# A change to a kernel

A Trainium2 kernel in raw Bass. Each change is traced through the code before it is run; then its result is given, and at the end why.

## The inputs

The reference program's inputs, by name, type and shape:

~~~text
L0_attn_x: float32 [8, 512, 128]
L0_attn_Wq: float32 [128, 128]
L0_attn_Wk: float32 [128, 128]
L0_attn_Wv: float32 [128, 128]
L0_ffn_gate_w: float32 [32, 128]
L0_ffn_e_bias: float32 [32]
L0_ffn_up_w: float32 [32, 64, 128]
L0_ffn_down_w: float32 [32, 128, 64]
L0_ffn_shared_up_w: float32 [256, 128]
L0_ffn_shared_down_w: float32 [128, 256]
~~~

## The kernel

This version passes the check below. Parts that the changes do not touch are left out, as marked.

~~~python
from contextlib import ExitStack
import concourse.bass as bass
import numpy as np
from concourse import mybir
F32 = mybir.dt.float32
F32R = mybir.dt.float32r
ALU = mybir.AluOpType
ACT = mybir.ActivationFunctionType
AXX = mybir.AxisListType.X
P = 128
B, T, D = 8, 512, 128
TT = T // P
NT = B * TT
H, HD = 16, 8
QUAD = 4
NQ = H // QUAD
NE, EI = 32, 64
SI = 256
NG, GE = 8, 4
TOPG, TOPK = 4, 6
ROUTED_SCALE = 2.5
SLICES = NE * EI // P
EPS = P // EI
NSH = SI // P
PARTS = 3
VW = 32
LOW, MARK = -3.0e38, 3.0e38
EPS_LN = 1e-5
TWO_ONES = np.array([0x3F803F80], np.uint32).view(np.float32)[0]
UNITS = B * SLICES
STEPS = B * NQ
COPIES = 4
ROWS = COPIES * HD
SC_ROWS = ROWS + 1
ST_ROWS = ROWS + 3
SIDE = 64
TILES = TT * QUAD
GATES = 4
RING = 2
RELUS = 4
STORES = 8
LOADS = 4
MAXES = 2
LAG = 2
AHEAD = 12
FIRST_AHEAD = 8
SC_HEAD = (1, 0, 3, 2)
SC_AT = {}
def place_scores():
    at = TILES + FIRST_AHEAD
    for u in range(UNITS):
        due = min(TILES * (u // TT + 1) + AHEAD + (u % TT + 1) * QUAD, TILES * STEPS)
        left = max(0, due - at)
        if u < TT:
            left = min(left, QUAD + 1)
        for h in range(QUAD):
            n = -(-left // (QUAD - h))
            SC_AT[u, h] = list(range(at, at + n))
            at += n
            left -= n
    assert at == TILES * STEPS
place_scores()
def build(nc, x, wqT, wkT, wvT, gateT, e_bias, upT, down, shared_upT, shared_down, rope, ident_d,
          expert_rows, head_rows, out):
    ctx = ExitStack()
    with ctx:
        def sb(name, shape, dt=F32):
            return ctx.enter_context(nc.sbuf_tensor(name, shape, dt))
        def sem(name):
            return ctx.enter_context(nc.semaphore(name))
        q_dram = nc.dram_tensor("q_stack", (H, COPIES, HD, B * T), F32).ap()
        k_dram = nc.dram_tensor("k_stack", (H, COPIES, HD, B * T), F32).ap()
        gate_dram = nc.dram_tensor("gate_rows", (B * NE, T), F32).ap()
# ... lines 74 to 79 left out
        ident = sb("ident", [P, P])
        gate_at = sb("gate_at", [P, RING, GATES, T])
        x_in = gate_at[:].rearrange("p r g t -> p (r g t)").rearrange("p (n d) -> p n d", d=D)
        stats = sb("stats", [P, NT, 6]); mv = sb("mv", [P, NT, 2])
        ln = sb("ln", [P, 4, NT])
        qk32 = sb("qk32", [P, 2, B * T])
        stacks = sb("stacks", [P, NQ, 2, 2, T], F32R)
        qk_parts = sb("qk_parts", [P, 2, 2, T], F32R)
        x_res = sb("x_res", [P, TT, D])
        v_aug = sb("v_aug", [P, 2, TT, H, VW])
        probs = sb("probs", [P, 2, QUAD, T])
        xn = probs[:].rearrange("p a h t -> p (a h t)").rearrange("p (t d) -> p t d", d=D)
        relu = sb("relu", [P, RELUS, T])
# ... lines 93 to 95 left out
        gates = sb("gates", [P, TT, NE])
        gT = sb("gT", [NE, T])
        att_sb = sb("att_sb", [P, T])
        rec = sb("rec", [P, TT * QUAD])
        att_y = sb("att_y", [P, TT, NQ, QUAD * HD])
        y = sb("y", [P, 2, T])
        nmax = sb("nmax", [P, 2, TILES])
        n_parts = sb("n_parts", [P, 2, 2, 2 * TT], F32R)
        m_parts = sb("m_parts", [2 * TILES, P], F32R)
        sig = sb("sig", [P, NT, NE])
        sc = sb("sc", [P, TT, NE]); tmp = sb("tmp", [P, TT, NE])
        pair = sb("pair", [P, 6, TT, NG])
        gsc = sb("gsc", [P, TT, NG + TOPG]); gtop = sb("gtop", [P, TT, 8])
        gmark = sb("gmark", [P, TT, NG + TOPG])
        msk = sb("msk", [P, TT, NE + 2]); etop = sb("etop", [P, TT, 8]); emark = sb("emark", [P, TT, NE + 2])
        wsum = sb("wsum", [P, 2, TT])
        bank = [ctx.enter_context(nc.psum_tensor(n, [P, 512], F32))
                for n in ("sc0", "sc1", "st0", "st1", "pv", "upb", "tr", "acc")]
        qk_b = (bank[4], bank[7])
        sc_b, st_b, pv_b, up_b, tr_b, acc_b = bank[0:2], bank[2:4], bank[4], bank[5], bank[6], bank[7]
        x_ld = [sem(f"x_ld{i}") for i in range(B)]
        id_ld = sem("id_ld"); w_ld = sem("w_ld"); w2_ld = sem("w2_ld"); x_res_ld = sem("x_res_ld")
        st_ld = [sem(f"st_ld{j}") for j in range(NQ)]
        m_ld = [sem(f"m_ld{j}") for j in range(NQ)]
        gate_ld = [sem(f"gate_ld{i}") for i in range(RING)]
        stored = sem("stored"); gate_stored = sem("gate_stored"); y_stored = sem("y_stored")
        set_ready = sem("set_ready")
        link = sem("link"); var_ready = sem("var_ready"); std_ready = sem("std_ready"); inv_ready = sem("inv_ready")
        xn_ready = sem("xn_ready"); xn_pool = sem("xn_pool"); xnT_psum = sem("xnT_psum"); xnT_ready = sem("xnT_ready")
        lg_psum = sem("lg_psum"); lgT_ready = sem("lgT_ready"); logit_ready = sem("logit_ready"); sig_ready = sem("sig_ready")
        route_step = sem("route_step"); gates_ready = sem("gates_ready"); gT_ready = sem("gT_ready")
        proj_ready = sem("proj_ready"); qk32_ready = sem("qk32_ready")
        hi_ready = sem("hi_ready"); lo_ready = sem("lo_ready")
        s_done = sem("s_done"); s_read = sem("s_read")
        n_hi = sem("n_hi"); n_lo = sem("n_lo"); m_turned = sem("m_turned"); m_ready = sem("m_ready")
        t_done = sem("t_done"); probs_ready = sem("probs_ready")
        pv_done = sem("pv_done"); att_ready = sem("att_ready"); att_turned = sem("att_turned")
        rec_ready = sem("rec_ready"); atty_ready = sem("atty_ready")
        v_done = sem("v_done"); v_ready = sem("v_ready")
        gate_turned = sem("gate_turned")
        up_done = sem("up_done"); relu_ready = sem("relu_ready")
        gated_ready = sem("gated_ready"); g_ready = sem("g_ready")
        sh_done = sem("sh_done"); sh_relu = sem("sh_relu"); sh_ready = sem("sh_ready")
        down_done = sem("down_done"); shdown_done = sem("shdown_done")
        sum_ready = sem("sum_ready"); y_ready = sem("y_ready")
        V_UNIT, SH_UNIT, GATE_UNIT = 3, (7, 11), 12
        MAX_KT, ATT_KT = 1, 2
        CUT_SLOT = 0
        SHDOWN_UNIT = (4, 5)
        SQUARE_UNIT = (8, 13)
        SPLIT_UNIT = (5, 6, 7, 8)
        SUM_UNIT, Y_UNIT = 2, 4
        DVE_LN, POOL_LN = (0, 1, 2), (3, 4, 5, 6, 7)
        LN_GROUPS = (slice(0, TT), slice(TT, NT // 2), slice(NT // 2, NT))
        LOGITS = ((0,), (1, 2, 3), (4, 5, 6, 7))
        NW1 = 5
        ROUTE_AT = (0, 2, 5, 7, 9, 11, 13, 15, 18, 20)
        ROUTE_PIECES, ROUTE_STEPS = len(ROUTE_AT) - 1, ROUTE_AT[-1]
        PRELUDE = [("warm", 32), ("x", 0), ("warm", 6), ("q", 0), ("k", 0), ("logits", 0), ("warm", 36), ("x", 1),
                   ("warm", 6), ("q", 1), ("k", 1), ("x", 2), ("x", 3), ("q", 2), ("k", 2), ("warm", 20),
                   ("std", 2), ("sig", 0)]
        BESIDE = [("q", 3), ("k", 3), ("logits", 1), ("x", 4), ("logits_out", 1), ("q", 4), ("k", 4), ("v", 0),
                  ("x", 5), ("shared", 0), ("q", 5), ("shared", 1), ("k", 5), ("gate", 0)]
        BEHIND = [("x", 6), ("q", 6), ("k", 6), ("x", 7), ("logits", 2), ("q", 7), ("k", 7), ("logits_out", 2)]
        ROUTE_FROM = 2
        Q_COPIES, K_COPIES = ((0, 1), (2, 3)), ((0, 2), (1, 3))
        def head_at(i):
            h = SC_HEAD[i % QUAD]
            return h % 2, h // 2, i // QUAD
        def turn_b(i):
            return up_b if i in (0, 2) else tr_b
        def max_column(i):
            side, pr, qt = head_at(i)
            return side * (2 * TT) + pr * TT + qt
        def wait(eng, semaphore, count):
            if count > 0:
                eng.wait_ge(semaphore, count)
        block = ctx.enter_context(nc.Block())
        @block.sync
        def _(sp):
            def load_x(i):
                sp.dma_start(x_in[:, i * TT:(i + 1) * TT, :],
                             x[i * T:(i + 1) * T, :].rearrange("(t p) d -> p t d", p=P)).then_inc(x_ld[i], 16)
            def store_parts(b):
                t_at = slice(b * T, (b + 1) * T)
                for w, dram, copies in ((0, q_dram, Q_COPIES), (1, k_dram, K_COPIES))[:2 if b else 1]:
                    for part, ready in ((0, hi_ready), (1, lo_ready)):
                        sp.wait_ge(ready, b * 2 + w + 1)
                        for c in copies[part]:
                            sp.dma_start(dram[:, c, :, t_at], qk_parts[:, w, part, :].bitcast(F32)
                                         ).then_inc(stored, 16)
            def load_stack(b, j):
                t_at = slice(b * T, (b + 1) * T)
                sp.wait_ge(stored, (b + 1) * (STORES * 16))
                for w, dram in ((0, q_dram), (1, k_dram)):
                    rows = dram[j * QUAD:(j + 1) * QUAD, :, :, t_at].rearrange("(r e) c d t -> e (c d) r t", e=2)
                    for e in range(2):
                        sp.dma_start(stacks[e * SIDE:e * SIDE + ROWS, j, w, :, :].bitcast(F32), rows[e]
                                     ).then_inc(st_ld[j], 16)
            def load_max(s):
                sp.wait_ge(m_ready, s + 1)
                for e in range(2):
                    row = e * SIDE + SC_ROWS
                    sp.dma_start(stacks[row:row + 2, s % NQ, 0, :, :].rearrange("o r (q t) -> o (r q) t", t=P)
                                 .bitcast(F32), m_parts[e * TILES:(e + 1) * TILES, :].bitcast(F32)
                                 ).then_inc(m_ld[s % NQ], 16)
            def store_gates(b):
                sp.wait_ge(gT_ready, b + 1)
                sp.dma_start(gate_dram[b * NE:(b + 1) * NE, :], gT[:]).then_inc(gate_stored, 16)
            def load_gates(group):
                b, j = group // NQ, group % NQ
                if j == 0:
                    sp.wait_ge(gate_stored, (b + 1) * 16)
                wait(sp, g_ready, (group - RING + 1) * GATES)
                for e in range(EPS):
                    sp.dma_start(gate_at[e * EI:(e + 1) * EI, group % RING, :, :],
                                 gate_dram[b * NE:(b + 1) * NE, :].rearrange("(j n e) t -> j e n t", n=GATES, e=EPS)[j, e]
                                 .partition_broadcast(EI)).then_inc(gate_ld[group % RING], 16)
            def load_residual(b):
                wait(sp, sum_ready, b)
                sp.dma_start(x_res[:], x[b * T:(b + 1) * T, :].rearrange("(t p) d -> p t d", p=P)
                             ).then_inc(x_res_ld, 16)
            def store_y(b):
                sp.wait_ge(y_ready, b + 1)
                sp.dma_start(out[b * T:(b + 1) * T, :].rearrange("(t p) d -> p t d", p=P),
                             y[:, 1, :].rearrange("p (t d) -> p t d", d=D)).then_inc(y_stored, 16)
# ... lines 222 to 246 left out
            for s in range(STEPS):
# ... lines 248 to 258 left out
                if b + 1 < B:
                    sp.wait_ge(t_done, (s + 1) * TILES)
                    load_stack(b + 1, j)
            store_y(B - 1)
            sp.wait_ge(y_stored, B * 16)
        @block.gpsimd
        def _(pool):
            def set_rows(quads):
                for e in range(2):
                    at = slice(e * SIDE + ROWS, (e + 1) * SIDE)
                    for w in range(2):
                        last = nc.gpsimd.memset(stacks[at, quads, w].bitcast(F32), float(w))
                last.then_inc(set_ready, 1)
            def set_v(i, count):
                nc.gpsimd.memset(v_aug[:, i], 0.0).then_inc(set_ready, 1)
                pool.wait_ge(set_ready, count)
                nc.gpsimd.memset(v_aug[:, i, :, :, HD:HD + 1], 1.0).then_inc(set_ready, 1)
            def split(b, k):
                w, part = k // 2, k % 2
                src = qk32[:, w, b * T:(b + 1) * T]
                if part == 0:
                    pool.wait_ge(qk32_ready, (b - 1) * 2 + w + 1)
                    pool.wait_ge(stored, b * (STORES * 16))
                    nc.gpsimd.tensor_copy(qk_parts[:, w, 0, :], src).then_inc(hi_ready, 1)
                else:
                    pool.wait_ge(hi_ready, b * 2 + w + 1)
                    nc.gpsimd.tensor_tensor(qk_parts[:, w, 1, :], src, qk_parts[:, w, 0, :].bitcast(F32),
                                            ALU.subtract).then_inc(lo_ready, 1)
            def square(b, i):
                pool.wait_ge(sh_relu, b * NSH + i + 1)
                nc.gpsimd.tensor_tensor(sh[:, i, :], sh[:, i, :], sh[:, i, :], ALU.mult).then_inc(sh_ready, 1)
            def gating(u):
                group = u // GATES
                pool.wait_ge(relu_ready, u + 1)
                if u % GATES == 0:
                    pool.wait_ge(gate_ld[group % RING], (group // RING + 1) * (EPS * 16))
                nc.gpsimd.tensor_tensor(gated[:, u % 2, :], gate_at[:, group % RING, u % GATES, :],
                                        relu[:, u % RELUS, :], ALU.mult).then_inc(gated_ready, 1)
                wait(pool, down_done, u - 1)
                pool.wait_ge(gated_ready, u + 1)
                nc.gpsimd.tensor_tensor(g[:, u % 2, :], gated[:, u % 2, :], relu[:, u % RELUS, :],
                                        ALU.mult).then_inc(g_ready, 1)
            def finish(b):
                pool.wait_ge(sum_ready, b + 1)
                pool.wait_ge(atty_ready, (b + 1) * NQ)
                wait(pool, y_stored, b * 16)
                nc.gpsimd.tensor_tensor(y[:, 1, :], y[:, 0, :], att_y[:].rearrange("p t j c -> p (t j c)"),
                                        ALU.add).then_inc(y_ready, 1)
            set_rows(slice(0, 2))
            pool.wait_ge(set_ready, 1)
            pool.wait_ge(xn_ready, 1)
            set_v(0, 2)
            for i in POOL_LN:
                pool.wait_ge(inv_ready, 1 if i < B // 2 else 2)
                for t in range(i * TT, (i + 1) * TT):
                    last = nc.gpsimd.tensor_scalar(xn[:, t, :], x_in[:, t, :], mv[:, t, 0:1], ln[:, 1, t:t + 1],
                                                   ALU.subtract, ALU.mult)
                last.then_inc(xn_pool, 1)
            pool.wait_ge(xn_pool, len(POOL_LN))
            set_rows(slice(2, 4))
            pool.wait_ge(set_ready, 4)
            for k in range(4):
                split(1, k)
            set_v(1, 5)
            for i in range(NSH):
                square(0, i)
            for u in range(UNITS):
                b, n = u // SLICES, u % SLICES
                gating(u)
                if n in SPLIT_UNIT and b + 2 < B:
# ... lines 329 to 335 left out
        def _(act):
            def std(i):
                act.wait_ge(var_ready, i + 1)
                nc.scalar.activation(ln[:, 1, LN_GROUPS[i]], ln[:, 0, LN_GROUPS[i]], ACT.Sqrt).then_inc(std_ready, 1)
            def rotate(i, w):
                act.wait_ge(proj_ready, i * 2 + w + 1)
                scale = fac[:, i * 2 + w:i * 2 + w + 1]
                if i == 0:
                    nc.scalar.activation(qk_parts[:, w, 0, :], qk_b[w][:], ACT.Copy, scale=scale
                                         ).then_inc(hi_ready, 1)
                else:
                    nc.scalar.activation(qk32[:, w, i * T:(i + 1) * T], qk_b[w][:], ACT.Copy, scale=scale
                                         ).then_inc(qk32_ready, 1)
            def store_first_k(part):
                act.wait_ge((hi_ready, lo_ready)[part], 2)
                for c in K_COPIES[part]:
                    act.dma_start(k_dram[:, c, :, 0:T], qk_parts[:, 1, part, :].bitcast(F32)).then_inc(stored, 16)
            def router_scores(i):
                act.wait_ge(logit_ready, i + 1)
                batches = LOGITS[i]
                tiles = slice(batches[0] * TT, (batches[-1] + 1) * TT)
                n = len(batches)
                nc.scalar.activation(sig[:, tiles, :].rearrange("p (b t) e -> p t b e", t=TT),
                                     st_b[i > 0][:, 0:TT * n * NE].rearrange("p (t b e) -> p t b e", t=TT, b=n),
                                     ACT.Sigmoid).then_inc(sig_ready, 1)
            def logits_evac(i):
                act.wait_ge(lg_psum, i)
                rows = len(LOGITS[i]) * NE
                nc.scalar.activation(gated[0:rows, i - 1, :], st_b[0][0:rows, :], ACT.Copy).then_inc(lgT_ready, 1)
            def v_out(b):
                act.wait_ge(v_done, b + 1)
                if b < 2:
                    act.wait_ge(set_ready, (3, 6)[b])
                wait(act, pv_done, (b - 1) * SLICES)
                src = (tr_b if b else up_b)[:]
                nc.scalar.activation(v_aug[:, b % 2, :, :, 0:HD],
                                     src.rearrange("p (t h d) -> p t h d", t=TT, h=H),
                                     ACT.Copy).then_inc(v_ready, 1)
            def shared_relu(b, i):
                act.wait_ge(sh_done, b * NSH + i + 1)
                wait(act, shdown_done, (b - 1) * NSH + i + 1)
                nc.scalar.activation(sh[:, i, :], (tr_b if b else up_b)[:], ACT.Relu).then_inc(sh_relu, 1)
            def max_rows(s):
                act.wait_ge(m_turned, s + 1)
                if s:
                    act.wait_ge(m_ld[(s - 1) % NQ], ((s - 1) // NQ + 1) * (MAXES * 16))
                nc.scalar.activation(m_parts[:], tr_b[0:2 * TILES, 0:P], ACT.Copy).then_inc(m_ready, 1)
            def gate_out(b):
                act.wait_ge(gate_turned, b + 1)
                wait(act, gate_stored, b * 16)
                nc.scalar.activation(gT[:, :], tr_b[0:NE, :], ACT.Copy).then_inc(gT_ready, 1)
            def exponent(u, h):
                act.wait_ge(t_done, u * QUAD + h + 1)
                if h == 0:
                    wait(act, pv_done, u - 1)
                nc.scalar.activation(probs[:, u % 2, h, :], st_b[h % 2][:], ACT.Exp).then_inc(probs_ready, 1)
            def relu_out(u):
                act.wait_ge(up_done, u + 1)
                wait(act, g_ready, u - RELUS + 1)
                nc.scalar.activation(relu[:, u % RELUS, :], up_b[:], ACT.Relu).then_inc(relu_ready, 1)
            def att_evac(q):
                act.wait_ge(pv_done, (q + 1) * TT)
                wait(act, att_turned, q)
                nc.scalar.activation(att_sb[:], pv_b[:], ACT.Copy).then_inc(att_ready, 1)
            std(0)
            act.wait_ge(w_ld, NW1 * 16)
            for kind, i in PRELUDE + BESIDE + [("max", 0)] + BEHIND:
                if kind == "x":
# ... lines 404 to 424 left out
                elif kind == "v":
                    v_out(0)
                elif kind == "shared":
                    shared_relu(0, i)
            for u in range(UNITS):
                b, n, kt, q = u // SLICES, u % SLICES, u % TT, u // TT
                exponent(u, 0)
                exponent(u, 1)
                if u:
                    relu_out(u - 1)
                exponent(u, 2)
                exponent(u, 3)
                if kt == 0 and q:
                    att_evac(q - 1)
                if kt == MAX_KT and q + 1 < STEPS:
                    max_rows(q + 1)
                if b + 1 < B:
                    if n == V_UNIT:
# ... lines 443 to 450 left out
        def _(dve):
            done = [0]
            def then(ins):
                done[0] += 1
                ins.then_inc(link, 1)
                dve.wait_ge(link, done[0])
            def stats_of(tiles):
                for t in range(tiles.start, tiles.stop):
                    if t % TT == 0:
                        dve.wait_ge(x_ld[t // TT], 16)
                    last = nc.vector.bn_stats(stats[:, t, :], x_in[:, t, :])
                then(last)
                for t in range(tiles.start, tiles.stop):
                    last = nc.vector.bn_aggr(mv[:, t, :], stats[:, t, :])
                then(last)
                nc.vector.tensor_scalar_add(ln[:, 0, tiles], mv[:, tiles, 1], EPS_LN).then_inc(var_ready, 1)
            def invert(i):
                tiles = LN_GROUPS[i]
                dve.wait_ge(std_ready, i + 1)
                l4 = [ln[:, k, tiles] for k in range(4)]
                then(nc.vector.reciprocal(l4[2], l4[1]))
                then(nc.vector.tensor_tensor(l4[3], l4[0], l4[2], ALU.mult))
                then(nc.vector.tensor_tensor(l4[2], l4[3], l4[1], ALU.add))
                then(nc.vector.tensor_scalar(l4[3], l4[2], 0.5, None, ALU.mult))
                return nc.vector.reciprocal(l4[1], l4[3])
            def normalise(i):
                for t in range(i * TT, (i + 1) * TT):
                    last = nc.vector.tensor_scalar(xn[:, t, :], x_in[:, t, :], mv[:, t, 0:1], ln[:, 1, t:t + 1],
                                                   ALU.subtract, ALU.mult)
                last.then_inc(xn_ready, 1)
            def first_low(w):
                dve.wait_ge(hi_ready, w + 1)
                nc.vector.scalar_tensor_tensor(qk_parts[:, w, 1, :], qk_b[w][:], fac[:, w:w + 1],
                                               qk_parts[:, w, 0, :].bitcast(F32), ALU.mult, ALU.subtract
                                               ).then_inc(lo_ready, 1)
            def route(b, piece):
                count = [ROUTE_AT[piece]]
                def then(ins):
                    count[0] += 1
                    ins.then_inc(route_step, 1)
                    dve.wait_ge(route_step, b * ROUTE_STEPS + count[0])
# ... lines 492 to 538 left out
                elif piece == 8:
                    then(nc.vector.reciprocal(wsum[:, 0, :], wsum[:, 1, :]))
                    then(nc.vector.tensor_scalar(wsum[:, 1, :], wsum[:, 0, :], ROUTED_SCALE, None, ALU.mult))
                    wait(dve, gate_turned, b)
                    nc.vector.tensor_tensor(gates[:], tmp[:],
                                            wsum[:, 1, :].unsqueeze(2).to_broadcast([P, TT, NE]), ALU.mult
                                            ).then_inc(gates_ready, 1)
                assert count[0] == ROUTE_AT[piece + 1]
            def row_max(tile):
                s, i = tile // TILES, tile % TILES
                dve.wait_ge(s_done, tile + 1)
                if i == 0:
                    wait(dve, n_lo, s - 1)
                at = max_column(i)
                nc.vector.tensor_reduce(out=nmax[:, s % 2, at:at + 1], in_=sc_b[i % 2][:],
                                        op=ALU.max, axis=AXX, negate=True).then_inc(s_read, 1)
            def cut_max(s):
                dve.wait_ge(s_read, (s + 1) * TILES)
                wait(dve, m_turned, s)
                src = nmax[:, s % 2, :].rearrange("p (e c) -> p e c", e=2)
                nc.vector.tensor_copy(n_parts[:, :, 0, :], src).then_inc(n_hi, 1)
                dve.wait_ge(n_hi, s + 1)
                nc.vector.tensor_tensor(n_parts[:, :, 1, :], src, n_parts[:, :, 0, :].bitcast(F32), ALU.subtract
                                        ).then_inc(n_lo, 1)
            def att_out(q):
                j = q % NQ
                dve.wait_ge(att_turned, q + 1)
                if j == 0:
                    wait(dve, y_ready, q // NQ)
                a4 = tr_b[:].rearrange("p (n c) -> p n c", c=VW)
                nc.vector.reciprocal(rec[:].unsqueeze(2), a4[:, :, HD:HD + 1]).then_inc(rec_ready, 1)
                dve.wait_ge(rec_ready, q + 1)
                nc.vector.tensor_tensor(att_y[:, :, j, :].rearrange("p t (h d) -> p t h d", d=HD),
                                        a4[:, :, 0:HD].rearrange("p (t h) d -> p t h d", h=QUAD),
                                        rec[:].rearrange("p (t h) -> p t h", h=QUAD).unsqueeze(3)
                                        .to_broadcast([P, TT, QUAD, HD]), ALU.mult).then_inc(atty_ready, 1)
            def add_residual(b):
                dve.wait_ge(x_res_ld, (b + 1) * 16)
                dve.wait_ge(down_done, (b + 1) * SLICES)
                wait(dve, y_ready, b)
                nc.vector.tensor_tensor(y[:, 0, :], acc_b[:], x_res[:].rearrange("p t d -> p (t d)"),
                                        ALU.add).then_inc(sum_ready, 1)
            nc.vector.memset(gsc[:, :, NG:], LOW)
            nc.vector.memset(msk[:, :, NE:], LOW)
            stats_of(LN_GROUPS[0])
            then(invert(0))
            normalise(0)
            stats_of(LN_GROUPS[1])
            first_low(0)
            first_low(1)
            then(invert(1))
# ... lines 590 to 619 left out
        def _(pe):
            def transpose_x(i):
                if i in DVE_LN:
                    pe.wait_ge(xn_ready, DVE_LN.index(i) + 1)
                else:
                    pe.wait_ge(xn_pool, POOL_LN.index(i) + 1)
                if i >= 2:
                    pe.wait_ge(xnT_ready, i - 1 if i < 4 else i)
                if i == 6:
                    pe.wait_ge(m_ready, 1)
                for t in range(TT):
                    last = nc.tensor.transpose(turn_b(i)[:, t * P:(t + 1) * P], xn[:, i * TT + t, :], ident[:])
                last.then_inc(xnT_psum, 1)
            def project(i, w):
                pe.wait_ge(xnT_ready, i + 1)
                if i == 1:
                    pe.wait_ge(lo_ready, w + 1)
                elif i:
                    pe.wait_ge(qk32_ready, (i - 2) * 2 + w + 1)
                nc.tensor.matmul(qk_b[w][:], (wq, wk)[w][:], xnT[:, i * T:(i + 1) * T],
                                 start=True, stop=True).then_inc(proj_ready, 1)
            def warm(n):
                for _ in range(n):
                    nc.tensor.transpose(sc_b[0][:, 0:P], ident[:], ident[:])
# ... lines 644 to 659 left out
            def logits_transpose(i):
                pe.wait_ge(lgT_ready, i)
                if i > 1:
                    pe.wait_ge(sig_ready, i)
                rows = len(LOGITS[i]) * NE
                for t in range(TT):
                    m = nc.tensor.transpose(st_b[1][:, t * rows:(t + 1) * rows], gated[0:rows, i - 1, t * P:(t + 1) * P],
                                            ident[0:rows, 0:rows])
                m.then_inc(logit_ready, 1)
            def make_v(b):
                for t in range(TT):
                    m = nc.tensor.matmul((tr_b if b else up_b)[:, t * P:(t + 1) * P],
                                         xnT[:, b * T + t * P:b * T + (t + 1) * P], wv[:], start=True, stop=True)
                m.then_inc(v_done, 1)
            def shared_up(b, i):
                nc.tensor.matmul((tr_b if b else up_b)[:], sup[:, i * P:(i + 1) * P], xnT[:, b * T:(b + 1) * T],
                                 start=True, stop=True).then_inc(sh_done, 1)
            def gate_transpose(b):
                pe.wait_ge(gates_ready, b + 1)
                for t in range(TT):
                    m = nc.tensor.transpose(tr_b[0:NE, t * P:(t + 1) * P], gates[:, t, :], ident[:])
                m.then_inc(gate_turned, 1)
            def max_transpose(s):
                pe.wait_ge(n_lo, s + 1)
                nc.tensor.transpose(tr_b[0:2 * TILES, 0:P],
                                    n_parts[:].rearrange("p e k c -> p (e k c)").bitcast(F32), ident[:]
                                    ).then_inc(m_turned, 1)
            def att_transpose(q):
                pe.wait_ge(att_ready, q + 1)
                for t in range(TT):
                    m = nc.tensor.transpose(tr_b[:, t * P:(t + 1) * P], att_sb[:, t * P:(t + 1) * P], ident[:])
                m.then_inc(att_turned, 1)
            def score(tile):
                s, i = tile // TILES, tile % TILES
                side, pr, qt = head_at(i)
                rows = slice(side * SIDE, side * SIDE + SC_ROWS)
                if i == 0:
                    pe.wait_ge(st_ld[s % NQ], (s // NQ + 1) * (LOADS * 16))
                    if s in (0, 2):
                        pe.wait_ge(set_ready, (1, 4)[s // 2])
                wait(pe, s_read, tile - 1)
                nc.tensor.matmul(sc_b[i % 2][:], stacks[rows, s % NQ, 0, pr, qt * P:(qt + 1) * P],
                                 stacks[rows, s % NQ, 1, pr, :], start=True, stop=True).then_inc(s_done, 1)
            def weights_product(u, h):
                j, kt = u // TT % NQ, u % TT
                side, pr = h % 2, h // 2
                rows = slice(side * SIDE, side * SIDE + ST_ROWS)
                if kt == 0 and h == 0:
                    pe.wait_ge(m_ld[j], (u // SLICES + 1) * (MAXES * 16))
                wait(pe, probs_ready, u * QUAD + h - 1)
                nc.tensor.matmul(st_b[h % 2][:], stacks[rows, j, 1, pr, kt * P:(kt + 1) * P],
                                 stacks[rows, j, 0, pr, :], start=True, stop=True).then_inc(t_done, 1)
            def pv(u):
                b, j, kt = u // SLICES, u // TT % NQ, u % TT
                if u % SLICES == 0:
                    pe.wait_ge(v_ready, b + 1)
                pe.wait_ge(probs_ready, (u + 1) * QUAD)
                if kt == 0:
                    wait(pe, att_ready, u // TT)
                for h in range(QUAD):
                    m = nc.tensor.matmul(pv_b[h * VW:(h + 1) * VW, :], v_aug[:, b % 2, kt, j * QUAD + h, :],
                                         probs[:, u % 2, h, :], start=kt == 0, stop=kt == TT - 1)
                m.then_inc(pv_done, 1)
            def down_slice(src, weights, first, end):
                for t in range(TT):
                    m = nc.tensor.matmul(acc_b[:, t * P:(t + 1) * P], src[:, t * P:(t + 1) * P], weights,
                                         start=first and t == 0, stop=end, skip_group_check=True)
                return m
            def expert_down(u):
                b, n = u // SLICES, u % SLICES
                pe.wait_ge(g_ready, u + 1)
                if n == 0:
                    wait(pe, sum_ready, b)
                down_slice(g[:, u % 2, :], dn[:, n, :], n == 0, n == SLICES - 1).then_inc(down_done, 1)
            def shared_down(b, i):
                pe.wait_ge(sh_ready, b * NSH + i + 1)
                down_slice(sh[:, i, :], sdn[:, i, :], False, False).then_inc(shdown_done, 1)
            def expert_up(u):
                b, n = u // SLICES, u % SLICES
                wait(pe, relu_ready, u)
                nc.tensor.matmul(up_b[:], up[:, n * P:(n + 1) * P], xnT[:, b * T:(b + 1) * T],
                                 start=True, stop=True).then_inc(up_done, 1)
            def prelude(kind, i):
                if kind == "x":
# ... lines 744 to 781 left out
            pe.wait_ge(qk32_ready, 2 * (B - 1))
            pe.wait_ge(sig_ready, len(LOGITS))
            pe.wait_ge(w2_ld, 5 * 16)
            pe.wait_ge(sh_relu, NSH)
            for u in range(UNITS):
                b, n, kt, q = u // SLICES, u % SLICES, u % TT, u // TT
                for h in range(QUAD):
                    weights_product(u, h)
                    for tile in SC_AT[u, h]:
                        score(tile)
                    if h == 1 and u:
                        pv(u - 1)
                if kt == MAX_KT and q + 1 < STEPS:
                    if q == 0:
                        pe.wait_ge(m_ready, 1)
                    elif n == 1 or b + 1 == B:
                        wait(pe, atty_ready, q - 1)
                    elif n == 5:
                        pe.wait_ge(v_ready, b + 2)
# ... lines 801 to 805 left out
                if kt == ATT_KT and q:
                    if q < STEPS - 1:
                        pe.wait_ge(m_ready, q + 2)
                    else:
                        pe.wait_ge(atty_ready, q - 1)
                    att_transpose(q - 1)
                if b + 1 < B:
                    if n == V_UNIT:
                        wait(pe, atty_ready, q)
                        if b == 0:
                            pe.wait_ge(m_ready, 2)
                        make_v(b + 1)
                    if n in SH_UNIT:
                        pe.wait_ge(atty_ready, q)
                        shared_up(b + 1, SH_UNIT.index(n))
                    if n == GATE_UNIT:
                        pe.wait_ge(sh_relu, (b + 2) * NSH)
                        gate_transpose(b + 1)
                if n in SHDOWN_UNIT:
                    shared_down(b, SHDOWN_UNIT.index(n))
                if u >= LAG:
                    expert_down(u - LAG)
                expert_up(u)
            pv(UNITS - 1)
            for u in range(UNITS - LAG, UNITS):
                expert_down(u)
            pe.wait_ge(atty_ready, STEPS - 1)
            att_transpose(STEPS - 1)
def kernel(L0_attn_x, L0_attn_Wq, L0_attn_Wk, L0_attn_Wv, L0_ffn_gate_w, L0_ffn_e_bias, L0_ffn_up_w,
           L0_ffn_down_w, L0_ffn_shared_up_w, L0_ffn_shared_down_w):
    from concourse import bacc
    from concourse.bass_utils import run_bass_kernel_spmd
    half = HD // 2
    theta = 1.0 / 10000.0 ** (np.arange(0, HD, 2, dtype=np.float64) / HD)
    angle = np.arange(B, dtype=np.float64)[:, None] * theta[None, :]
    turn = np.concatenate([np.cos(angle) + np.sin(angle), np.cos(angle) - np.sin(angle)], axis=1)
    assert turn.shape == (B, 2 * half)
    rope = np.tile(np.stack([turn / np.sqrt(HD), turn], axis=1).reshape(2 * B, HD).T, (H, 1)).astype(np.float32)
    def lay(a):
        return np.ascontiguousarray(a)
    x = np.asarray(L0_attn_x)
    arrays = {
        "x": lay(x.reshape(B * T, D)),
        "wqT": lay(np.asarray(L0_attn_Wq).T),
        "wkT": lay(np.asarray(L0_attn_Wk).T),
        "wvT": lay(np.asarray(L0_attn_Wv).T),
        "gateT": lay(np.asarray(L0_ffn_gate_w).T),
        "e_bias": lay(np.asarray(L0_ffn_e_bias)),
        "upT": lay(np.asarray(L0_ffn_up_w).reshape(NE * EI, D).T),
        "down": lay(np.asarray(L0_ffn_down_w).transpose(0, 2, 1).reshape(NE * EI, D)),
        "shared_upT": lay(np.asarray(L0_ffn_shared_up_w).T),
        "shared_down": lay(np.asarray(L0_ffn_shared_down_w).T),
        "rope": lay(rope),
        "ident_d": np.eye(P, dtype=np.float32),
        "expert_rows": np.tile(np.eye(NE, dtype=np.float32), (PARTS, 1)),
        "head_rows": np.repeat(np.tile(np.eye(QUAD, dtype=np.float32), (PARTS, 1)), T // 2, axis=1) * TWO_ONES,
    }
    nc = bacc.Bacc("TRN2", target_bir_lowering=False, num_devices=1)
    args = [nc.dram_tensor(f"in_{n}", a.shape, mybir.dt.from_np(a.dtype), kind="ExternalInput").ap()
            for n, a in arrays.items()]
    out = nc.dram_tensor("out", (B * T, D), F32, kind="ExternalOutput").ap()
    build(nc, *args, out)
    r = run_bass_kernel_spmd(nc, [{f"in_{n}": a for n, a in arrays.items()}], core_ids=[0])
    return r.results[0]["out"].reshape(B, T, D)
~~~

## The check

Each version is built for the chip and then run in the instruction-level simulator with its race detector on. The run must end, and the outputs must be finite and agree with the reference within bounds. A version can fail by a data race, a semaphore race, a deadlock, NaN or inf, wrong values, a read of memory that it has not written, or a refusal by the build. The simulator fills memory that was never written with NaN and refuses most reads of bytes that still belong to an earlier tile.

## Change 1, to the kernel above

~~~diff
--- before.py
+++ after.py
@@ -4,6 +4,7 @@
 from concourse import mybir
 F32 = mybir.dt.float32
 F32R = mybir.dt.float32r
+BF16 = mybir.dt.bfloat16
 ALU = mybir.AluOpType
 ACT = mybir.ActivationFunctionType
 AXX = mybir.AxisListType.X
@@ -31,20 +32,18 @@
 STEPS = B * NQ
 COPIES = 4
 ROWS = COPIES * HD
-SC_ROWS = ROWS + 1
-ST_ROWS = ROWS + 3
-SIDE = 64
+MAX_PARTS = 3
 TILES = TT * QUAD
 GATES = 4
 RING = 2
 RELUS = 4
 STORES = 8
-LOADS = 4
+LOADS = 2
 MAXES = 2
 LAG = 2
 AHEAD = 12
 FIRST_AHEAD = 8
-SC_HEAD = (1, 0, 3, 2)
+SC_HEAD = (2, 3, 0, 1)
 SC_AT = {}
 def place_scores():
     at = TILES + FIRST_AHEAD
@@ -83,7 +82,7 @@
         stats = sb("stats", [P, NT, 6]); mv = sb("mv", [P, NT, 2])
         ln = sb("ln", [P, 4, NT])
         qk32 = sb("qk32", [P, 2, B * T])
-        stacks = sb("stacks", [P, NQ, 2, 2, T], F32R)
+        stacks = sb("stacks", [P, NQ, 2, T], F32R)
         qk_parts = sb("qk_parts", [P, 2, 2, T], F32R)
         x_res = sb("x_res", [P, TT, D])
         v_aug = sb("v_aug", [P, 2, TT, H, VW])
@@ -99,9 +98,11 @@
         rec = sb("rec", [P, TT * QUAD])
         att_y = sb("att_y", [P, TT, NQ, QUAD * HD])
         y = sb("y", [P, 2, T])
-        nmax = sb("nmax", [P, 2, TILES])
-        n_parts = sb("n_parts", [P, 2, 2, 2 * TT], F32R)
-        m_parts = sb("m_parts", [2 * TILES, P], F32R)
+        nmax = sb("nmax", [P, 2, TILES]); n_rest = sb("n_rest", [P, 2, 2 * TT])
+        n_parts = sb("n_parts", [P, 2, MAX_PARTS, 2 * TT], BF16)
+        m_parts = sb("m_parts", [MAX_PARTS * TILES, P], BF16)
+        m_rows = sb("m_rows", [P, 2, 2, T], BF16)
+        ones = sb("ones", [P, P], BF16); ident_b = sb("ident_b", [P, P], BF16)
         sig = sb("sig", [P, NT, NE])
         sc = sb("sc", [P, TT, NE]); tmp = sb("tmp", [P, TT, NE])
         pair = sb("pair", [P, 6, TT, NG])
@@ -127,7 +128,8 @@
         proj_ready = sem("proj_ready"); qk32_ready = sem("qk32_ready")
         hi_ready = sem("hi_ready"); lo_ready = sem("lo_ready")
         s_done = sem("s_done"); s_read = sem("s_read")
-        n_hi = sem("n_hi"); n_lo = sem("n_lo"); m_turned = sem("m_turned"); m_ready = sem("m_ready")
+        n_step = sem("n_step"); n_cut = sem("n_cut"); ident_ready = sem("ident_ready"); ones_ready = sem("ones_ready")
+        m_turned = sem("m_turned"); m_ready = sem("m_ready")
         t_done = sem("t_done"); probs_ready = sem("probs_ready")
         pv_done = sem("pv_done"); att_ready = sem("att_ready"); att_turned = sem("att_turned")
         rec_ready = sem("rec_ready"); atty_ready = sem("atty_ready")
@@ -160,13 +162,16 @@
         ROUTE_FROM = 2
         Q_COPIES, K_COPIES = ((0, 1), (2, 3)), ((0, 2), (1, 3))
         def head_at(i):
-            h = SC_HEAD[i % QUAD]
-            return h % 2, h // 2, i // QUAD
+            return SC_HEAD[i % QUAD], i // QUAD
+        def rows_of(h):
+            return slice(h * ROWS, (h + 1) * ROWS)
+        def max_rows_of(h):
+            return slice(h % 2 * ROWS, h % 2 * ROWS + MAX_PARTS)
         def turn_b(i):
             return up_b if i in (0, 2) else tr_b
         def max_column(i):
-            side, pr, qt = head_at(i)
-            return side * (2 * TT) + pr * TT + qt
+            h, qt = head_at(i)
+            return h % 2 * (2 * TT) + h // 2 * TT + qt
         def wait(eng, semaphore, count):
             if count > 0:
                 eng.wait_ge(semaphore, count)
@@ -188,17 +193,16 @@
                 t_at = slice(b * T, (b + 1) * T)
                 sp.wait_ge(stored, (b + 1) * (STORES * 16))
                 for w, dram in ((0, q_dram), (1, k_dram)):
-                    rows = dram[j * QUAD:(j + 1) * QUAD, :, :, t_at].rearrange("(r e) c d t -> e (c d) r t", e=2)
-                    for e in range(2):
-                        sp.dma_start(stacks[e * SIDE:e * SIDE + ROWS, j, w, :, :].bitcast(F32), rows[e]
-                                     ).then_inc(st_ld[j], 16)
+                    sp.dma_start(stacks[:, j, w, :].bitcast(F32),
+                                 dram[j * QUAD:(j + 1) * QUAD, :, :, t_at].rearrange("h c d t -> (h c d) t")
+                                 ).then_inc(st_ld[j], 16)
             def load_max(s):
                 sp.wait_ge(m_ready, s + 1)
+                wait(sp, t_done, (s - 1) * TILES)
                 for e in range(2):
-                    row = e * SIDE + SC_ROWS
-                    sp.dma_start(stacks[row:row + 2, s % NQ, 0, :, :].rearrange("o r (q t) -> o (r q) t", t=P)
-                                 .bitcast(F32), m_parts[e * TILES:(e + 1) * TILES, :].bitcast(F32)
-                                 ).then_inc(m_ld[s % NQ], 16)
+                    at = e * MAX_PARTS * 2 * TT
+                    sp.dma_start(m_rows[max_rows_of(e), s % 2, :, :].rearrange("o r (q t) -> o (r q) t", t=P),
+                                 m_parts[at:at + MAX_PARTS * 2 * TT, :]).then_inc(m_ld[s % NQ], 16)
             def store_gates(b):
                 sp.wait_ge(gT_ready, b + 1)
                 sp.dma_start(gate_dram[b * NE:(b + 1) * NE, :], gT[:]).then_inc(gate_stored, 16)
@@ -263,12 +267,6 @@
             sp.wait_ge(y_stored, B * 16)
         @block.gpsimd
         def _(pool):
-            def set_rows(quads):
-                for e in range(2):
-                    at = slice(e * SIDE + ROWS, (e + 1) * SIDE)
-                    for w in range(2):
-                        last = nc.gpsimd.memset(stacks[at, quads, w].bitcast(F32), float(w))
-                last.then_inc(set_ready, 1)
             def set_v(i, count):
                 nc.gpsimd.memset(v_aug[:, i], 0.0).then_inc(set_ready, 1)
                 pool.wait_ge(set_ready, count)
@@ -304,10 +302,9 @@
                 wait(pool, y_stored, b * 16)
                 nc.gpsimd.tensor_tensor(y[:, 1, :], y[:, 0, :], att_y[:].rearrange("p t j c -> p (t j c)"),
                                         ALU.add).then_inc(y_ready, 1)
-            set_rows(slice(0, 2))
-            pool.wait_ge(set_ready, 1)
+            nc.gpsimd.memset(ones[:], 1.0).then_inc(ones_ready, 1)
             pool.wait_ge(xn_ready, 1)
-            set_v(0, 2)
+            set_v(0, 1)
             for i in POOL_LN:
                 pool.wait_ge(inv_ready, 1 if i < B // 2 else 2)
                 for t in range(i * TT, (i + 1) * TT):
@@ -315,11 +312,9 @@
                                                    ALU.subtract, ALU.mult)
                 last.then_inc(xn_pool, 1)
             pool.wait_ge(xn_pool, len(POOL_LN))
-            set_rows(slice(2, 4))
-            pool.wait_ge(set_ready, 4)
             for k in range(4):
                 split(1, k)
-            set_v(1, 5)
+            set_v(1, 3)
             for i in range(NSH):
                 square(0, i)
             for u in range(UNITS):
@@ -365,7 +360,7 @@
             def v_out(b):
                 act.wait_ge(v_done, b + 1)
                 if b < 2:
-                    act.wait_ge(set_ready, (3, 6)[b])
+                    act.wait_ge(set_ready, (2, 4)[b])
                 wait(act, pv_done, (b - 1) * SLICES)
                 src = (tr_b if b else up_b)[:]
                 nc.scalar.activation(v_aug[:, b % 2, :, :, 0:HD],
@@ -379,7 +374,7 @@
                 act.wait_ge(m_turned, s + 1)
                 if s:
                     act.wait_ge(m_ld[(s - 1) % NQ], ((s - 1) // NQ + 1) * (MAXES * 16))
-                nc.scalar.activation(m_parts[:], tr_b[0:2 * TILES, 0:P], ACT.Copy).then_inc(m_ready, 1)
+                nc.scalar.activation(m_parts[:], tr_b[0:MAX_PARTS * TILES, 0:P], ACT.Copy).then_inc(m_ready, 1)
             def gate_out(b):
                 act.wait_ge(gate_turned, b + 1)
                 wait(act, gate_stored, b * 16)
@@ -428,12 +423,10 @@
                     shared_relu(0, i)
             for u in range(UNITS):
                 b, n, kt, q = u // SLICES, u % SLICES, u % TT, u // TT
-                exponent(u, 0)
-                exponent(u, 1)
                 if u:
                     relu_out(u - 1)
-                exponent(u, 2)
-                exponent(u, 3)
+                for h in range(QUAD):
+                    exponent(u, h)
                 if kt == 0 and q:
                     att_evac(q - 1)
                 if kt == MAX_KT and q + 1 < STEPS:
@@ -548,7 +541,7 @@
                 s, i = tile // TILES, tile % TILES
                 dve.wait_ge(s_done, tile + 1)
                 if i == 0:
-                    wait(dve, n_lo, s - 1)
+                    wait(dve, n_cut, s - 1)
                 at = max_column(i)
                 nc.vector.tensor_reduce(out=nmax[:, s % 2, at:at + 1], in_=sc_b[i % 2][:],
                                         op=ALU.max, axis=AXX, negate=True).then_inc(s_read, 1)
@@ -556,10 +549,14 @@
                 dve.wait_ge(s_read, (s + 1) * TILES)
                 wait(dve, m_turned, s)
                 src = nmax[:, s % 2, :].rearrange("p (e c) -> p e c", e=2)
-                nc.vector.tensor_copy(n_parts[:, :, 0, :], src).then_inc(n_hi, 1)
-                dve.wait_ge(n_hi, s + 1)
-                nc.vector.tensor_tensor(n_parts[:, :, 1, :], src, n_parts[:, :, 0, :].bitcast(F32), ALU.subtract
-                                        ).then_inc(n_lo, 1)
+                nc.vector.tensor_copy(n_parts[:, :, 0, :], src).then_inc(n_step, 1)
+                dve.wait_ge(n_step, s * MAX_PARTS + 1)
+                nc.vector.tensor_tensor(n_rest[:], src, n_parts[:, :, 0, :], ALU.subtract).then_inc(n_step, 1)
+                dve.wait_ge(n_step, s * MAX_PARTS + 2)
+                nc.vector.tensor_copy(n_parts[:, :, 1, :], n_rest[:]).then_inc(n_step, 1)
+                dve.wait_ge(n_step, s * MAX_PARTS + 3)
+                nc.vector.tensor_tensor(n_parts[:, :, 2, :], n_rest[:], n_parts[:, :, 1, :], ALU.subtract
+                                        ).then_inc(n_cut, 1)
             def att_out(q):
                 j = q % NQ
                 dve.wait_ge(att_turned, q + 1)
@@ -580,6 +577,8 @@
                                         ALU.add).then_inc(sum_ready, 1)
             nc.vector.memset(gsc[:, :, NG:], LOW)
             nc.vector.memset(msk[:, :, NE:], LOW)
+            dve.wait_ge(id_ld, 16)
+            nc.vector.tensor_copy(ident_b[:], ident[:]).then_inc(ident_ready, 1)
             stats_of(LN_GROUPS[0])
             then(invert(0))
             normalise(0)
@@ -680,10 +679,11 @@
                     m = nc.tensor.transpose(tr_b[0:NE, t * P:(t + 1) * P], gates[:, t, :], ident[:])
                 m.then_inc(gate_turned, 1)
             def max_transpose(s):
-                pe.wait_ge(n_lo, s + 1)
-                nc.tensor.transpose(tr_b[0:2 * TILES, 0:P],
-                                    n_parts[:].rearrange("p e k c -> p (e k c)").bitcast(F32), ident[:]
-                                    ).then_inc(m_turned, 1)
+                if s == 0:
+                    pe.wait_ge(ident_ready, 1)
+                pe.wait_ge(n_cut, s + 1)
+                nc.tensor.matmul(tr_b[0:MAX_PARTS * TILES, 0:P], n_parts[:].rearrange("p e k c -> p (e k c)"),
+                                 ident_b[:], start=True, stop=True).then_inc(m_turned, 1)
             def att_transpose(q):
                 pe.wait_ge(att_ready, q + 1)
                 for t in range(TT):
@@ -691,24 +691,25 @@
                 m.then_inc(att_turned, 1)
             def score(tile):
                 s, i = tile // TILES, tile % TILES
-                side, pr, qt = head_at(i)
-                rows = slice(side * SIDE, side * SIDE + SC_ROWS)
+                h, qt = head_at(i)
                 if i == 0:
                     pe.wait_ge(st_ld[s % NQ], (s // NQ + 1) * (LOADS * 16))
-                    if s in (0, 2):
-                        pe.wait_ge(set_ready, (1, 4)[s // 2])
                 wait(pe, s_read, tile - 1)
-                nc.tensor.matmul(sc_b[i % 2][:], stacks[rows, s % NQ, 0, pr, qt * P:(qt + 1) * P],
-                                 stacks[rows, s % NQ, 1, pr, :], start=True, stop=True).then_inc(s_done, 1)
+                nc.tensor.matmul(sc_b[i % 2][:], stacks[rows_of(h), s % NQ, 0, qt * P:(qt + 1) * P],
+                                 stacks[rows_of(h), s % NQ, 1, :], start=True, stop=True).then_inc(s_done, 1)
+            def weights_max(u, h):
+                j, kt = u // TT % NQ, u % TT
+                if kt == 0 and h == 0:
+                    pe.wait_ge(m_ld[j], (u // SLICES + 1) * (MAXES * 16))
+                if u == 0 and h == 0:
+                    pe.wait_ge(ones_ready, 1)
+                wait(pe, probs_ready, u * QUAD + h - 1)
+                nc.tensor.matmul(st_b[h % 2][:], ones[max_rows_of(h), :], m_rows[max_rows_of(h), u // TT % 2, h // 2, :],
+                                 start=True, stop=False)
             def weights_product(u, h):
                 j, kt = u // TT % NQ, u % TT
-                side, pr = h % 2, h // 2
-                rows = slice(side * SIDE, side * SIDE + ST_ROWS)
-                if kt == 0 and h == 0:
-                    pe.wait_ge(m_ld[j], (u // SLICES + 1) * (MAXES * 16))
-                wait(pe, probs_ready, u * QUAD + h - 1)
-                nc.tensor.matmul(st_b[h % 2][:], stacks[rows, j, 1, pr, kt * P:(kt + 1) * P],
-                                 stacks[rows, j, 0, pr, :], start=True, stop=True).then_inc(t_done, 1)
+                nc.tensor.matmul(st_b[h % 2][:], stacks[rows_of(h), j, 1, kt * P:(kt + 1) * P],
+                                 stacks[rows_of(h), j, 0, :], start=False, stop=True).then_inc(t_done, 1)
             def pv(u):
                 b, j, kt = u // SLICES, u // TT % NQ, u % TT
                 if u % SLICES == 0:
@@ -720,17 +721,21 @@
                     m = nc.tensor.matmul(pv_b[h * VW:(h + 1) * VW, :], v_aug[:, b % 2, kt, j * QUAD + h, :],
                                          probs[:, u % 2, h, :], start=kt == 0, stop=kt == TT - 1)
                 m.then_inc(pv_done, 1)
-            def down_slice(src, weights, first, end):
-                for t in range(TT):
+            def down_slice(src, weights, first, end, tiles=range(TT)):
+                for t in tiles:
                     m = nc.tensor.matmul(acc_b[:, t * P:(t + 1) * P], src[:, t * P:(t + 1) * P], weights,
                                          start=first and t == 0, stop=end, skip_group_check=True)
                 return m
-            def expert_down(u):
+            def expert_down(u, half):
                 b, n = u // SLICES, u % SLICES
-                pe.wait_ge(g_ready, u + 1)
-                if n == 0:
-                    wait(pe, sum_ready, b)
-                down_slice(g[:, u % 2, :], dn[:, n, :], n == 0, n == SLICES - 1).then_inc(down_done, 1)
+                if half == 0:
+                    pe.wait_ge(g_ready, u + 1)
+                    if n == 0:
+                        wait(pe, sum_ready, b)
+                last = down_slice(g[:, u % 2, :], dn[:, n, :], n == 0, n == SLICES - 1,
+                                  range(half * TT // 2, (half + 1) * TT // 2))
+                if half:
+                    last.then_inc(down_done, 1)
             def shared_down(b, i):
                 pe.wait_ge(sh_ready, b * NSH + i + 1)
                 down_slice(sh[:, i, :], sdn[:, i, :], False, False).then_inc(shdown_done, 1)
@@ -785,12 +790,18 @@
             pe.wait_ge(sh_relu, NSH)
             for u in range(UNITS):
                 b, n, kt, q = u // SLICES, u % SLICES, u % TT, u // TT
-                for h in range(QUAD):
+                for h in range(0, QUAD, 2):
+                    weights_max(u, h)
+                    weights_max(u, h + 1)
                     weights_product(u, h)
-                    for tile in SC_AT[u, h]:
+                    weights_product(u, h + 1)
+                    for tile in SC_AT[u, h] + SC_AT[u, h + 1]:
                         score(tile)
-                    if h == 1 and u:
-                        pv(u - 1)
+                    if h == 0:
+                        if u:
+                            pv(u - 1)
+                        if u >= LAG:
+                            expert_down(u - LAG, 0)
                 if kt == MAX_KT and q + 1 < STEPS:
                     if q == 0:
                         pe.wait_ge(m_ready, 1)
@@ -824,11 +835,12 @@
                 if n in SHDOWN_UNIT:
                     shared_down(b, SHDOWN_UNIT.index(n))
                 if u >= LAG:
-                    expert_down(u - LAG)
+                    expert_down(u - LAG, 1)
                 expert_up(u)
             pv(UNITS - 1)
             for u in range(UNITS - LAG, UNITS):
-                expert_down(u)
+                expert_down(u, 0)
+                expert_down(u, 1)
             pe.wait_ge(atty_ready, STEPS - 1)
             att_transpose(STEPS - 1)
 def kernel(L0_attn_x, L0_attn_Wq, L0_attn_Wk, L0_attn_Wv, L0_ffn_gate_w, L0_ffn_e_bias, L0_ffn_up_w,
~~~

### Trace

1. The diff, hunk by hunk.
 - Constants: `BF16`, `MAX_PARTS = 3`, `LOADS` 4 to 2, new `SC_HEAD`; the row constants go.
 - `stacks` loses its pair dimension. New: `n_rest`, `m_rows`, `ones`, `ident_b`. `n_parts` and `m_parts` become bf16 with three parts.
 - Semaphores `n_hi`/`n_lo` become `n_step`/`n_cut`; `ident_ready` and `ones_ready` are new.
 - `head_at`, `rows_of`, `max_rows_of` and `max_column` give new rows and columns.
 - `load_stack` uses one DMA per operand; `load_max` targets `m_rows` and waits on `t_done`.
 - Pool: `set_rows` goes, `ones` is set, the `set_v` counts change, and so do those in `v_out`.
 - ACT: `max_rows` copies 48 rows; `relu_out` moves before the exponents.
 - DVE: three-part `cut_max`; `ident_b` copy.
 - PE: `max_transpose` becomes a matmul; `score` is K=32; `weights_max` accumulates ahead of `weights_product`; `expert_down` is split in halves.

2. Stack load. `stacks[:, j, w, :]` is [128, 512]; the source is 4 heads x 4 copies x 8 dims x 512, whose row strides merge as (h c d). Head h lands at partitions 32h to 32h+31, which is `rows_of(h)`. Two DMAs give 32 per round, and `score` waits `(s // NQ + 1) * (LOADS * 16)`: 32 for s=0, 64 for s=4. The counts agree.

3. Removed waits. `set_rows` wrote the constant row and the filler rows of `stacks`; no reader remains, since `score` and `weights_product` take only the 32 loaded rows. `set_ready` now counts 1, 2 from `set_v(0, 1)` and 3, 4 from `set_v(1, 3)`; `v_out` waits 2 and 4. This closes.

4. Cutting the maxima. For s=0 `n_step` goes 1, 2, 3, with waits at 1, 2, 3; for s=1 the waits are 4, 5, 6, and for s=31 they are 94, 95, 96. Each read of `n_parts` or `n_rest` follows its writer's increment. Reuse of `n_parts` is held by `wait(dve, m_turned, s)`. The nmax slot is reused only after `n_cut` s-1, which covers cut s-2. Three bf16 parts carry roughly 24 bits, so precision is kept.

5. Turning the maxima. `n_parts` flattens to 2 x 3 x 8 = 48 columns, so the output is `tr_b[0:48, 0:P]`, fp32 in PSUM, from a bf16 matmul against `ident_b`. `ident_ready` guards that operand. Each product is one bf16 value times 1, so the bf16 copy into `m_parts` is exact.

6. `load_max`. Rows e*24 to e*24+23 are ordered (part, pair, query tile); the destination [3, 2, 512] becomes [3, 8, 128], the same order, at partitions 0-2 and 32-34. The slot is `s % 2`; `wait(sp, t_done, (s - 1) * TILES)` covers step s-2: s=2 waits 16, s=31 waits 480. Could a `weights_max` read still be running then? Its product comes later on TensorE, and the Trainium skill's tensor engine page says MATMULs start and complete in program order, so the product's increment covers it. `m_ld[j]` counts 32 per round, matching the wait.

7. Bits in the score banks. `weights_max` has start=True over 512 columns and 128 partitions, so all bits are set; `weights_product` has start=False and adds. Heads h and h+1 use different banks, so neither start clears the other's partial sum.

8. Do those two matmuls of one head use the same rows of the array?
 - h=0: max rows 0-2, product rows 0-31, both in row group 0, bank `st_b[0]`.
 - h=1: rows 32-34 and 32-63, both in row group 1, bank `st_b[1]`.
 - h=2: `max_rows_of` gives `h % 2 * ROWS` = 0, rows 0-2, row group 0; `rows_of(2)` gives rows 64-95, row group 2. Both write `st_b[0]`, all four quadrants.
 - h=3: rows 32-34 against 96-127, both into `st_b[1]`.

9. What stands between the writers for h=2? The order is `weights_max(u, 2)`, `weights_max(u, 3)`, `weights_product(u, 2)`, `weights_product(u, 3)`. `weights_product` carries no wait now, and `weights_max` carries no increment. The single matmul between them uses row group 1 and bank `st_b[1]`, so it waits for nothing of head 2. The same page describes matmuls in distinct row groups running concurrently, starting about 4 ns apart, while 512 columns need over 200 ns. In-order completion therefore does not keep the two apart. The Trainium skill's PSUM page says different row tiles cannot access the same bank at the same time, that software must synchronise them, and that this pairing raises a collision on one bank and quadrant. It is met at u=0, h=2 and repeated in every unit.

10. Did the earlier code have this exposure? Each head used a single matmul with K=35 at base 0 or 64, and `st_b[h % 2]` always paired with the same side, so each bank had one row tile. The score banks now see heads 2 and 0 in `sc_b[0]`, but `wait(pe, s_read, tile - 1)` puts a completed read between them. Only heads 2 and 3 of the `st_b` pairs are unguarded.

11. ACT order. `relu_out(u-1)` now precedes exponent(u, 0). It needs `up_done` u, issued at the end of PE trip u-1, and `g_ready` u-4. PE in trip u waits in `weights_max(u, 1)` for `probs_ready` 4u, all from trip u-1, and in `weights_max(u, 2)` for 4u+1, given by exponent(u, 0) after product(u, 0). No cycle appears here.

12. `expert_down` halves. Half 0 moves before heads 2 and 3. For u=18 it waits `sum_ready` 1, from `add_residual(0)`, which needs `down_done` 16, given at the end of PE trip 17. Does DVE reach `add_residual` without something from the rest of PE trip 18, such as later scores or `att_transpose`? The DVE loop is left out, so the order is not known, and the verdict does not rest on it. `down_done` itself is incremented only after half 1, and start=True falls only on t=0 of half 0, so the bits are right. `shared_down` falls between halves only at n=4, 5, where nothing starts.

13. New operands. Bases 0, 32, 64 and 96 are the allowed tile rows. `ones` is written before `ones_ready`, awaited at u=0. `stacks` shrinks from 32 KiB to 16 KiB per partition, more than the new buffers add.

14. Weighing. The arithmetic, layouts and semaphore counts close. The fault that the printed lines show is the pair of row tiles accumulating into one bank without a wait, for heads 2 and 3, from the first unit on. It would be reported as a PSUM bank conflict or an unordered access. A possible stall on `sum_ready` comes later and depends on unseen lines. The doubt left is whether the check treats TensorE queue order as enough; if it does, the values come out right. The forecast is a data race.

Verdict before the run: it fails with a data race (chance of passing: 42 in 100).

### Result

The version failed with a data race.

~~~text
PsumBankConflict: PSUM bank conflict (core 0): PE WRITE(st0) and the earlier PE WRITE(st0) both use PSUM bank 2, partitions 0-31, and nothing orders them: the earlier instruction is PE instruction #210 and engine PE is only synchronized with PE instructions through #207. PSUM collision: two Tensor Engine matmuls from different row tiles (stationary operands at SBUF partitions 0 and 64, tiling mode 32x128) write the same PSUM bank quadrant (partitions 0-127 and 0-127) without ordering. The PE array runs different row tiles of one tiling mode concurrently; on trn2 this is NRT error 1004 (PSUM_COLLISION) at 4 or more fp32 columns per matmul and silently wrong sums at 1-2 columns.
Prior Instruction I-5722 :  PE Matmult wait:S[probs_ready]>=1 out=[dt.float32@st0_set:[[512, 128], [1, 512]]] in=[dt.bfloat16@m_rows_set+512:[[2048, 3], [1, 512]], dt.bfloat16@ones_set:[[128, 3], [1, 128]]] start_tensor_calc=True stop_tensor_calc=False tile_size=(32, 128) tile_position=(0, 0) 
Current Instruction I-5725 :  PE Matmult out=[dt.float32@st0_set:[[512, 128], [1, 512]]] in=[dt.float32r@stacks_set+262144:[[4096, 32], [1, 512]], dt.float32r@stacks_set+262656:[[4096, 32], [1, 128]]] start_tensor_calc=False stop_tensor_calc=True tile_size=(32, 128) tile_position=(64, 0)  update:S[t_done]++1
~~~

## Trying a fix

Steps 8 and 9 found it: I-5722 is `weights_max(0, 2)`, tile position (0, 0), and I-5725 is `weights_product(0, 2)`, position (64, 0), both writing st0. The maxima need each head's own row group, so both `m_rows` halves are also loaded at 64 and 96.

~~~diff
--- before.py
+++ after.py
@@ -40,5 +40,5 @@
 STORES = 8
 LOADS = 2
-MAXES = 2
+MAXES = 4
 LAG = 2
 AHEAD = 12
@@ -167,5 +167,5 @@
             return slice(h * ROWS, (h + 1) * ROWS)
         def max_rows_of(h):
-            return slice(h % 2 * ROWS, h % 2 * ROWS + MAX_PARTS)
+            return slice(h * ROWS, h * ROWS + MAX_PARTS)
         def turn_b(i):
             return up_b if i in (0, 2) else tr_b
@@ -200,7 +200,7 @@
                 sp.wait_ge(m_ready, s + 1)
                 wait(sp, t_done, (s - 1) * TILES)
-                for e in range(2):
-                    at = e * MAX_PARTS * 2 * TT
-                    sp.dma_start(m_rows[max_rows_of(e), s % 2, :, :].rearrange("o r (q t) -> o (r q) t", t=P),
+                for h in range(QUAD):
+                    at = h % 2 * MAX_PARTS * 2 * TT
+                    sp.dma_start(m_rows[max_rows_of(h), s % 2, :, :].rearrange("o r (q t) -> o (r q) t", t=P),
                                  m_parts[at:at + MAX_PARTS * 2 * TT, :]).then_inc(m_ld[s % NQ], 16)
             def store_gates(b):
~~~

Each head's two matmuls then share one row group, 0, 32, 64 or 96, while `probs_ready` still separates heads sharing a bank. Four loads match `MAXES = 4`, giving 64 per round in both printed waits; `ones` covers all partitions and no buffer grows. The remaining risk is step 12's possible deadlock at u=18: `expert_down` half 0 awaits `sum_ready` before heads 2 and 3, and the vector loop's order is left out. Passing is likelier than not. Chance of passing: 75 in 100.

The patched version passed the check.

The run confirms that the patch cures the fault for heads 2 and 3; the patched version was not run on a chip. The change is kept whole. It gives up some economy: four maximum loads per step instead of two, and each head's partitions hold both pairs, of which `h // 2` reads one. The run also ended, so the stall at u=18 that the forecast feared, a guess about the left-out vector loop, does not occur.

## Why change 1 failed

The rule comes from the Trainium skill's PSUM page: two TensorE writes from different row tiles of one tiling mode may not reach one PSUM bank and quadrant unordered.

Before the change, one matmul per head read the maxima and the copies together, so no second write from another row tile followed inside a head; `probs_ready` separated the heads that share a bank.

A chip would be harmed too: the PSUM page measured error 1004 at 4 or more columns, and these matmuls have 512. This kernel on a chip: not run.

The trace in hindsight. Steps 8 and 9 decided it, one by listing each head's row groups and the other by looking for a wait or increment between the two writes. Step 10 rightly names what protected the earlier kernel.

The failing result settles the doubt in step 14: the check does not take TensorE queue order as enough across row tiles. Step 12's `sum_ready` question rested on the left-out DVE loop.

To carry over. When two TensorE matmuls write the same PSUM bank and quadrant, as when one matmul is split into two that accumulate, compare the start partitions of both stationary operands for every head or index. If they fall in different row tiles of one tiling mode, place them in one row tile, write to different banks where the sums need not meet, or order the two writes through a semaphore wait or an explicit drain, because TensorE issue order does not.
